# A change to a kernel

A Trainium2 kernel in Tile. Each change is traced through the code before it is run; then its result is given, and at the end why.

## The inputs

From the reference program:

~~~python
kernel_name = 'mk_sandwich_d1_jaxref_r2_320b6b'
_drawn_inputs = setup_inputs
def setup_inputs(seed: int=0):
    np.random.seed(seed)
    _w = jnp.asarray
    def _L0_attn_setup():
        import jax, jax.numpy as jnp
        import numpy as np
        D_MODEL = 512
        NUM_HEADS = 16
        HEAD_DIM = D_MODEL // NUM_HEADS
        ALPHA = 1.0
        key = jax.random.key(seed)
        ks = jax.random.split(key, 9)
        B, T, D = (2, 1024, D_MODEL)
        s = 1.0 / np.sqrt(D)
        inp = {'x': jax.random.normal(ks[0], (B, T, D), dtype=jnp.float32), 'Wq': jax.random.uniform(ks[1], (D, D), jnp.float32, -s, s), 'bq': jax.random.uniform(ks[2], (D,), jnp.float32, -s, s), 'Wk': jax.random.uniform(ks[3], (D, D), jnp.float32, -s, s), 'bk': jax.random.uniform(ks[4], (D,), jnp.float32, -s, s), 'Wv': jax.random.uniform(ks[5], (D, D), jnp.float32, -s, s), 'bv': jax.random.uniform(ks[6], (D,), jnp.float32, -s, s), 'Wo': jax.random.uniform(ks[7], (D, D), jnp.float32, -s, s), 'bo': jax.random.uniform(ks[8], (D,), jnp.float32, -s, s)}
        return inp
    _L0_attn_in = _L0_attn_setup()
    def _L0_ffn_setup():
        import jax, jax.numpy as jnp
        import numpy as np
        IN_FEATURES = 512
        ACT_BITS = 4
        def _hadamard(size: int) -> np.ndarray:
            h = np.array([[1.0]], dtype=np.float64)
            while h.shape[0] < size:
                h = np.block([[h, h], [h, -h]])
            return (h / np.sqrt(size)).astype(np.float32)
        def _quantize_activations(x, bits=ACT_BITS):
            pos = 2 ** (bits - 1) - 1
            neg = 2 ** (bits - 1)
            scale = jnp.clip(jnp.max(jnp.abs(jax.lax.stop_gradient(x)), axis=-1, keepdims=True), 1e-05) / pos
            q = jnp.clip(jnp.round(x / scale), -neg, pos) * scale
            return x + jax.lax.stop_gradient(q - x)
        def _ternary_quantize_ste(w):
            scale = jnp.clip(jnp.mean(jnp.abs(jax.lax.stop_gradient(w)), axis=1, keepdims=True), 1e-05)
            n = w / scale
            tern = jnp.where(n > 0.5, 1.0, jnp.where(n < -0.5, -1.0, 0.0))
            q = tern * scale
            return w + jax.lax.stop_gradient(q - w)
        key = jax.random.key(seed)
        k1, k2 = jax.random.split(key)
        x = jax.random.normal(k1, (8, 4096, IN_FEATURES), dtype=jnp.float32)
        bound = 1.0 / np.sqrt(IN_FEATURES)
        weight = jax.random.uniform(k2, (512, IN_FEATURES), dtype=jnp.float32, minval=-bound, maxval=bound)
        return {'x': x, 'weight': weight}
    _L0_ffn_in = _L0_ffn_setup()
    _d = {'L0_attn_x': _L0_attn_in['x'], 'L0_attn_Wq': _L0_attn_in['Wq'], 'L0_attn_bq': _L0_attn_in['bq'], 'L0_attn_Wk': _L0_attn_in['Wk'], 'L0_attn_bk': _L0_attn_in['bk'], 'L0_attn_Wv': _L0_attn_in['Wv'], 'L0_attn_bv': _L0_attn_in['bv'], 'L0_attn_Wo': _L0_attn_in['Wo'], 'L0_attn_bo': _L0_attn_in['bo'], 'L0_ffn_weight': _L0_ffn_in['weight']}
    _x0 = _d['L0_attn_x']
    _d['L0_attn_x'] = jax.random.normal(jax.random.fold_in(jax.random.key(seed), 1), (8, 1024, 512), dtype=_x0.dtype)
    del _x0
    return _d
def setup_inputs(seed=0):
    import zlib
    import numpy as np
    out = dict(_drawn_inputs(seed))
    spreads = {}
    factors = {}
    for name, (base, spread) in spreads.items():
        noise = np.random.default_rng([zlib.crc32(name.encode()), seed]).standard_normal(out[name].shape)
        drawn = base * np.exp(spread * noise) if base else spread * noise
        out[name] = jnp.asarray(drawn.astype(out[name].dtype))
    for name, factor in factors.items():
        out[name] = (out[name] * factor).astype(out[name].dtype)
    return out
~~~

## The kernel

This version passes the check below. Parts that the changes do not touch are left out, as marked.

~~~python
import math
from contextlib import ExitStack
import concourse.bass as bass
import concourse.tile as tile
from concourse import mybir
from concourse.masks import make_identity
from concourse._compat import with_exitstack
F32 = mybir.dt.float32
BF16 = mybir.dt.bfloat16
I32 = mybir.dt.int32
AF = mybir.ActivationFunctionType
ALU = mybir.AluOpType
AX = mybir.AxisListType
P = 128
B, T, D = 8, 1024, 512
H, HD = 16, 32
KD = D // P
CT = 512
NCHUNK = T // CT
TPC = CT // P
HPG = P // HD
NG = H // HPG
EPS = 1e-5
SCALE_MIN = 1e-5
QPOS = 7.0
MASKED = -3.0e38
ROUND = 12582912.0
ROOT_HD = math.sqrt(HD)
SLACK = 1.01
BAND_LIMIT = 12.5
NORM, REST = 4, 14
# ... lines 32 to 47 left out
):
    nc = tc.nc
    PSUM = bass.MemoryType.PSUM
    xf = x.rearrange("b t d -> (b t) d")
    of = out.rearrange("b t d -> (b t) d")
    const = ctx.enter_context(tc.tile_pool(name="const", bufs=1))
    ident = const.tile([P, P], F32, name="ident")
    make_identity(nc, ident)
    ident_bf = const.tile([P, P], BF16, name="ident_bf")
    nc.vector.tensor_copy(ident_bf, ident)
    neghalf = const.tile([P, TPC], F32, name="neghalf")
    nc.gpsimd.memset(neghalf, -0.5)
    round_col = const.tile([P, 1], F32, name="round_col")
    nc.gpsimd.memset(round_col, ROUND)
    half1 = const.tile([P, 1], F32, name="half1")
    nc.gpsimd.memset(half1, 0.5)
    ones = const.tile([P, P], F32, name="ones")
    nc.gpsimd.memset(ones, 1.0)
    decay_cols = const.tile([P, 2, 2], F32, name="decay_cols")
# ... lines 67 to 76 left out
    head_rows = const.tile([P, HD], BF16, name="head_rows")
# ... lines 78 to 80 left out
    bq_sb = const.tile([P, KD], F32, name="bq_sb")
    bk_sb = const.tile([P, KD], F32, name="bk_sb")
    bvT_sb = const.tile([P, KD], F32, name="bvT_sb")
    had_sb = const.tile([P, P], F32, name="had_sb")
    had0_sb = const.tile([P, P], F32, name="had0_sb")
    bqk_step = const.tile([P, 2, 2], F32, name="bqk_step")
    bo2 = const.tile([P, D], F32, name="bo2")
    allmax = const.tile([P, 1], F32, name="allmax")
    nc.gpsimd.memset(allmax, 0.0)
    ternT = const.tile([P, KD, D], BF16, name="ternT")
    wscale_row = const.tile([P, D], F32, name="wscale_row")
    def rstd_of(small, var, n, name):
        r = small.tile([P, n], F32, tag=f"rstd{n}", name=name)
        nc.gpsimd.tensor_scalar(r, var, EPS, None, ALU.add)
        nc.gpsimd.tensor_tensor(r, r, neghalf[:, :n], ALU.pow)
        return r
    def stats(small, src, name):
        st = small.tile([P, 6], F32, tag="st", name=f"st_{name}")
        mv = small.tile([P, 2], F32, tag="mv", name=f"mv_{name}")
        nc.vector.bn_stats(st, src)
        nc.vector.bn_aggr(mv, st)
        return mv
    def norm_in(pools, row0, xnT, t, name):
        xc = pools.row.tile([P, D], F32, tag="xc", name=f"xc_{name}", bufs=2)
# ... lines 105 to 108 left out
        xn = pools.row.tile([P, D], F32, tag="xn", name=f"xn_{name}", bufs=1)
        nmr = pools.small.tile([P, 1], F32, tag="nmr", name=f"nmr_{name}")
        nc.gpsimd.tensor_scalar(nmr, mv[:, 0:1], r, -1.0, ALU.mult, ALU.mult)
        yield
        nc.scalar.activation(xn, xc, AF.Identity, bias=nmr, scale=r)
        yield
        pt = pools.ps_m.tile([P, KD, P], F32, tag="pm", name=f"xnT_ps_{name}")
# ... lines 116 to 119 left out
    def project(pools, name, lhs, rhs):
        ps = pools.ps_m.tile([P, D], F32, tag="pm", name=f"{name}_ps")
        for k in range(KD):
            nc.tensor.matmul(ps, lhs(k), rhs(k), start=(k == 0), stop=(k == KD - 1))
        return ps
    def project_qk(pools, which, w, bias_sb, dst, xnT, o, n):
        osl = slice(o * P, (o + 1) * P)
        ps = project(pools, f"{which}_{n}_{o}", lambda k: w[:, k, osl], lambda k: xnT[:, k, :])
        nc.scalar.activation(dst[:, o, :], ps, AF.Identity, bias=bias_sb[:, o : o + 1])
    def project_v(pools, w, v, xnT, t, n):
        tsl = slice(t * P, (t + 1) * P)
        ps = project(pools, f"v_{n}_{t}", lambda k: xnT[:, k, tsl], lambda k: w[:, k, :])
        nc.scalar.copy(v[:, t, :], ps)
    def rest(pools, n, row0, oT):
        row, small = pools.row, pools.small
        xr = row.tile([P, D], F32, tag="xr", name=f"xr_{n}", bufs=2)
        nc.sync.dma_start(xr, xf[row0, :])
        yield
        ps = project(pools, f"o_{n}", oT, lambda k: wo_sb[:, k, :])
        yield
        y = row.tile([P, D], F32, tag="y", name=f"y_{n}", bufs=1)
# ... lines 141 to 143 left out
        ca = small.tile([P, 1], F32, tag="ca", name=f"ca_{n}")
        nc.gpsimd.tensor_scalar(ca, mva[:, 0:1], ra, -1.0, ALU.mult, ALU.mult)
        yield
        x1 = row.tile([P, D], F32, tag="x1", name=f"x1_{n}", bufs=3)
        nc.vector.scalar_tensor_tensor(x1, y, ra, xr, ALU.mult, ALU.add)
        half = D // 2
        u = row.tile([P, D], F32, tag="u", name=f"u_{n}", bufs=1)
# ... lines 151 to 153 left out
        w = row.tile([P, 2, 2, P], F32, tag="w", name=f"w_{n}", bufs=1)
# ... lines 155 to 157 left out
        pt = pools.ps_m.tile([P, KD, P], F32, tag="pm", name=f"wT_ps_{n}")
        for k in range(KD):
            nc.tensor.transpose(pt[:, k, :], w[:, k // 2, k % 2, :], ident)
        wT = row.tile([P, KD, P], F32, tag="wT", name=f"wT_{n}", bufs=1)
        nc.scalar.copy(wT, pt)
        yield
        xh = pools.ps_m.tile([P, D], F32, tag="pm", name=f"h_{n}_ps")
# ... lines 165 to 172 left out
        var = small.tile([P, 1], F32, tag="var", name=f"var_{n}")
# ... lines 174 to 176 left out
        rb = small.tile([P, 1], F32, tag="rstd1", name=f"rstd_b_{n}")
# ... lines 178 to 180 left out
        sc = small.tile([P, 1], F32, tag="sc", name=f"sc_{n}")
        nc.vector.tensor_reduce(sc, xh, AX.X, ALU.max, apply_absolute_value=True)
        yield
        nc.vector.tensor_scalar(sc, sc, rb, SCALE_MIN, ALU.mult, ALU.max)
        isc = small.tile([P, 1], F32, tag="isc", name=f"isc_{n}")
# ... lines 186 to 188 left out
        qf = row.tile([P, D], F32, tag="qf", name=f"qf_{n}", bufs=1)
        nc.scalar.activation(qf, xh, AF.Identity, bias=round_col, scale=isc)
        qi = row.tile([P, D], BF16, tag="qi", name=f"qi_{n}", bufs=1)
        nc.vector.tensor_scalar(qi, qf, ROUND, QPOS, ALU.subtract, ALU.min)
        yield
        pq = pools.ps_m.tile([P, KD, P], BF16, tag="pm", name=f"qiT_ps_{n}")
        for k in range(KD):
            nc.tensor.transpose(pq[:, k, :], qi[:, k * P : (k + 1) * P], ident_bf)
        qiT = row.tile([P, KD, P], BF16, tag="qiT", name=f"qiT_{n}", bufs=1)
# ... lines 198 to 201 left out
        y2 = row.tile([P, D], F32, tag="y2", name=f"y2_{n}", bufs=2)
# ... lines 203 to 206 left out
        cc = small.tile([P, 1], F32, tag="cc", name=f"cc_{n}")
# ... lines 208 to 216 left out
    class Banks:
        def __init__(self, pool):
            self.pool, self.turn, self.named = pool, 0, None
        def tile(self, shape, dtype, tag, name):
            at, self.named = self.turn if self.named is None else self.named, None
            self.turn = (at + 1) % 3
            return self.pool.tile(shape, dtype, tag=f"{tag}{at}", name=name)
    def band():
        es = ExitStack()
        pools = Pools()
        pools.row = es.enter_context(tc.tile_pool(name="row", bufs=2))
        pools.small = es.enter_context(tc.tile_pool(name="small", bufs=4))
        big = es.enter_context(tc.tile_pool(name="big", bufs=2))
        wts = es.enter_context(tc.tile_pool(name="wts", bufs=1))
        pools.ps_m = Banks(es.enter_context(tc.tile_pool(name="ps_m", bufs=1, space=PSUM)))
        ps_s = es.enter_context(tc.tile_pool(name="ps_s", bufs=1, space=PSUM))
        ps_a = es.enter_context(tc.tile_pool(name="ps_a", bufs=1, space=PSUM))
        small, row = pools.small, pools.row
        class Chunk:
            def __init__(self, at):
                self.at = at
                self.b, self.c = divmod(at, NCHUNK)
                self.n = f"{self.b}_{self.c}"
                self.rests = []
        def norm_tile(ch, t):
            if t == 0:
                ch.xnT = big.tile([P, KD, CT], F32, tag="xnT", name=f"xnT_{ch.n}")
            r0 = ch.b * T + ch.c * CT + t * P
            return norm_in(pools, slice(r0, r0 + P), ch.xnT, t, f"{ch.n}_{t}")
        def norms_of(ch, which, srcs):
            ps = pools.ps_m.tile([P, CT], F32, tag="pm", name=f"n{which}_{ch.n}")
            for g, sq in enumerate(srcs):
                nc.tensor.matmul(
                    ps[g * HD : (g + 1) * HD, :], head_rows, sq, start=True, stop=True
                )
            return ps
        def largest_of(ch, which, ps):
            m = small.tile([P, 1], F32, tag=f"m{which}", name=f"m{which}_{ch.n}")
            nc.vector.tensor_reduce(m, ps, AX.X, ALU.max)
            return m
        def squares(ch, which, src):
            sq = row.tile([P, KD, CT], BF16, tag="sq", name=f"sq{which}_{ch.n}", bufs=1)
            for o in range(0, KD, 2):
                nc.scalar.activation(sq[:, o : o + 2, :], src[:, o : o + 2, :], AF.Square)
            return [sq[:, o, :] for o in range(KD)]
        HB = 2
        HW = HB * P
        class Weight:
            def __init__(self, w, name):
                self.w, self.name = w, name
                self.a11, self.a12 = w[:, :HB, :HW], w[:, HB:, :HW]
                self.a21, self.a22 = w[:, :HB, HW:], w[:, HB:, HW:]
            def combine(self):
                made = []
                for i in (1, 2, 4):
                    made.append(wts.tile([P, HB, HW], F32, name=f"{self.name}_s{i}"))
                s1, s2, s4 = made
                nc.gpsimd.tensor_tensor(s1, self.a21, self.a22, ALU.add)
                nc.gpsimd.tensor_tensor(s2, s1, self.a11, ALU.subtract)
                nc.gpsimd.tensor_tensor(s4, self.a12, s2, ALU.subtract)
                self.parts = {1: self.a11, 2: self.a12, 3: s4, 5: s1, 6: s2}
            def replace(self, engine=nc.gpsimd):
                engine.tensor_tensor(self.a21, self.a11, self.a21, ALU.subtract)
                engine.tensor_scalar(self.a22, self.a22, -1.0, None, ALU.mult)
                self.parts.update({4: self.a22, 7: self.a21})
        class Projections:
            ORDER = (1, 2, 6, 7, 5, 4, 3)
            def __init__(self, ch, before):
                self.ch, self.before, self.done, self.undrained = ch, before, 0, []
                ch.qT = big.tile([P, KD, CT], F32, tag="qT", name=f"qT_{ch.n}")
                ch.kT = big.tile([P, KD, CT], F32, tag="kT", name=f"kT_{ch.n}")
                ch.v = big.tile([P, TPC, D], F32, tag="v", name=f"v_{ch.n}")
            def combine(self, which, engine=nc.gpsimd):
                x = self.ch.xnT
                b11, b12 = x[:, :HB, :HW], x[:, :HB, HW:]
                b21, b22 = x[:, HB:, :HW], x[:, HB:, HW:]
                if which == 0:
                    t = big.tile([P, KD, HB, HW], F32, tag="T", name=f"T_{self.ch.n}", bufs=1)
                    self.t = t
                    engine.tensor_tensor(t[:, 0], b12, b11, ALU.subtract)
                    engine.tensor_tensor(t[:, 1], b22, t[:, 0], ALU.subtract)
                    self.parts = {1: b11, 2: b21, 3: b22, 5: t[:, 0], 6: t[:, 1]}
                elif which == 1:
                    nc.gpsimd.tensor_tensor(self.t[:, 2], b22, b12, ALU.subtract)
                    self.parts[7] = self.t[:, 2]
                else:
                    nc.gpsimd.tensor_tensor(self.t[:, 3], self.t[:, 1], b21, ALU.subtract)
                    self.parts[4] = self.t[:, 3]
            def product(self):
                kind, at = divmod(self.done, len(self.ORDER))
                self.done += 1
                which = self.ORDER[at]
                name = f"{'qkv'[kind]}{which}_{ch.n}"
                w, x = weights[kind].parts[which], self.parts[which]
                ps = pools.ps_m.tile([P, HB, HW], F32, tag="pm", name=f"{name}_ps")
                for o in range(HB):
                    osl = slice(o * P, (o + 1) * P)
                    for i in range(HB):
                        a, b = (x, w) if kind == 2 else (w, x)
                        nc.tensor.matmul(
                            ps[:, o, :], a[:, i, osl], b[:, i, :], start=(i == 0), stop=(i == HB - 1)
                        )
                self.undrained.append((kind, which, ps, name))
            def drain(self):
                ch = self.ch
                kind, which, ps, name = self.undrained.pop(0)
                dst = (ch.qT, ch.kT, ch.v)[kind]
                lo, hi = slice(0, HB), slice(HB, KD)
                left, right = slice(0, HW), slice(HW, 2 * HW)
                c11, c22 = dst[:, lo, left], dst[:, hi, right]
                c12, c21 = dst[:, lo, right], dst[:, hi, left]
                if kind == 2:
                    c12, c21 = c21, c12
                if which == 1:
                    self.u = row.tile([P, HB, HW], F32, tag="u2", name=f"u2_{name}", bufs=2)
                    if kind == 2:
                        nc.scalar.copy(self.u, ps)
                    else:
                        for o in range(HB):
                            nc.scalar.activation(
                                self.u[:, o, :],
                                ps[:, o, :],
                                AF.Identity,
                                bias=(bq_sb, bk_sb)[kind][:, o : o + 1],
                            )
                elif which == 2:
                    nc.vector.tensor_tensor(c11, ps, self.u, ALU.add)
                elif which == 6:
                    nc.vector.tensor_tensor(self.u, ps, self.u, ALU.add)
                elif which == 7:
                    self.u3 = row.tile([P, HB, HW], F32, tag="u3", name=f"u3_{name}", bufs=1)
                    if kind == 2:
                        nc.vector.tensor_tensor(self.u3, ps, self.u, ALU.add)
                    else:
                        for o in range(HB):
                            nc.vector.scalar_tensor_tensor(
                                self.u3[:, o, :],
                                ps[:, o, :],
                                bqk_step[:, kind, o : o + 1],
                                self.u[:, o, :],
                                ALU.add,
                                ALU.add,
                            )
                elif which == 5:
                    nc.vector.tensor_tensor(c22, ps, self.u3, ALU.add)
                    nc.vector.tensor_tensor(self.u, ps, self.u, ALU.add)
                elif which == 4:
                    nc.vector.tensor_tensor(c21, ps, self.u3, ALU.add)
                else:
                    nc.vector.tensor_tensor(c12, ps, self.u, ALU.add)
            def square(self):
                ch = self.ch
                self.sq = squares(ch, "k", ch.kT) if self.done >= 14 else squares(ch, "q", ch.qT)
            def bound(self):
                self.which = "q" if self.done < 14 else "k"
                self.norms = norms_of(self.ch, self.which, self.sq)
            def largest(self):
                if self.which == "q":
                    self.ch.mq = largest_of(self.ch, "q", self.norms)
                else:
                    self.ch.mk = largest_of(self.ch, "k", self.norms)
                    self.multiply()
            def multiply(self):
                ch, before = self.ch, self.before
                if ch.c:
                    mk = small.tile([P, 1], F32, tag="mkb", name=f"mkb_{ch.n}")
                    nc.vector.tensor_tensor(mk, ch.mk, before.mk, ALU.max)
                    mb = small.tile([P, 1], F32, tag="mb", name=f"mb_{ch.n}")
                    nc.vector.tensor_tensor(mb, ch.mq, before.mq, ALU.max)
                    nc.vector.tensor_tensor(mb, mb, mk, ALU.mult)
                    nc.vector.tensor_tensor(allmax, allmax, mb, ALU.max)
                else:
                    mk = ch.mk
                m2 = small.tile([P, 1], F32, tag="m2", name=f"m2_{ch.n}")
                nc.vector.tensor_tensor(m2, ch.mq, mk, ALU.mult)
                self.diag = diagonal(m2, ch.n)
            def shift(self):
                ch = self.ch
                shift = small.tile([P, 1], F32, tag="shift", name=f"shift_{ch.n}")
                nc.gpsimd.tensor_tensor(shift, spread_max(self.diag, ch.n), half1, ALU.pow)
                nc.gpsimd.tensor_scalar(shift, shift, -SLACK, -0.5, ALU.mult, ALU.add)
                nc.gpsimd.tensor_scalar(shift, shift, ROUND, None, ALU.add)
                nc.gpsimd.tensor_scalar(shift, shift, ROUND, None, ALU.subtract)
                ch.bias = small.tile([P, 2, 2], F32, tag="bias", name=f"bias_{ch.n}")
                nc.gpsimd.tensor_scalar(ch.bias, decay_cols, shift, None, ALU.add)
        def diagonal(col, n):
            diag = row.tile([P, P], F32, tag="diag", name=f"diag_{n}", bufs=1)
            nc.vector.tensor_scalar(diag, ident, col, None, ALU.mult)
            return diag
        def spread_max(diag, n):
            ps = pools.ps_m.tile([P, P], F32, tag="pm", name=f"m_ps_{n}")
            nc.tensor.matmul(ps, ones, diag, start=True, stop=True)
            m = small.tile([P, 1], F32, tag="spread", name=f"spread_{n}")
            nc.vector.tensor_reduce(m, ps, AX.X, ALU.max)
            return m
        class Unit:
            def __init__(self, ch, before, u):
                self.ch, self.before = ch, before
                self.half, self.g = divmod(u, NG)
                self.oT = ch.oT[self.half]
                self.n = f"{ch.n}_{self.half}_{self.g}"
                self.first = ch.c == 0 and self.half == 0
            def keys(self, which):
                m = 2 * self.half + which
                return (self.before, TPC - 1) if m < 0 else (self.ch, m)
            PARTS = ((0, 0, 2 * P, P), (-1, 0, P, 0), (1, P, P, 3 * P))
            HALF = P // 2
            HALVES = (
                (0, 0, 0, 3), (0, 1, 1, 3), (1, 0, 2, 2), (-1, 1, 0, 2), (-1, 0, 0, 1), (1, 1, 3, 1),
            )
            def parts(self):
                return [p for p in self.PARTS if not (self.first and p[0] < 0)]
            def scores(self):
# ... lines 430 to 448 left out
                pr = big.tile([P, HPG, 2, 2, P], F32, tag="pr", name=f"pr_{self.n}")
# ... lines 450 to 461 left out
            def mask(self):
                own = self.pr[:, :, :, 1, :]
                nc.gpsimd.affine_select(
                    out=own,
                    in_=own,
                    compare_op=ALU.is_ge,
                    fill=0.0,
                    base=0,
                    pattern=[[0, HPG], [0, 2], [1, P]],
                    channel_multiplier=-1,
                )
            def add_keys(self, engine=nc.gpsimd):
                self.both = big.tile([P, HPG, 2, P], F32, tag="both", name=f"both_{self.n}", bufs=1)
                pr, r0 = self.pr, 1 if self.first else 0
                engine.tensor_tensor(
                    self.both[:, :, r0:], pr[:, :, r0:, 0, :], pr[:, :, r0:, 1, :], ALU.add
                )
                if self.first:
                    nc.gpsimd.tensor_copy(self.both[:, :, 0], pr[:, :, 0, 1, :])
            def values(self):
                av = ps_a.tile([P, 2, 2 * P], F32, tag="av", name=f"av_{self.n}")
                pr = self.pr.rearrange("p h r o c -> p h (r o c)")
                parts = self.parts()
                for at_part, (which, qc, w, sc) in enumerate(parts):
                    kc, at = self.keys(which)
                    for hh in range(HPG):
                        h = self.g * HPG + hh
                        nc.tensor.matmul(
# ... lines 490 to 492 left out
                            start=(at_part == 0),
                            stop=(at_part == len(parts) - 1),
                            skip_group_check=True,
                        )
                for hh in range(HPG):
                    nc.tensor.matmul(
                        av[hh * HD : (hh + 1) * HD, 1, :],
                        ones[:, :HD],
                        self.both[:, hh].rearrange("p r c -> p (r c)"),
                        start=True,
                        stop=True,
                        skip_group_check=True,
                    )
                self.av = av
            def divide(self):
                av = self.av
                nblk = 2 * P // HD
                st = row.tile([P, nblk, HD], F32, tag="st", name=f"sumT_{self.n}", bufs=1)
                nc.vector.transpose(st.rearrange("p b c -> p (b c)"), av[:, 1, :])
                rc = small.tile([P, nblk], F32, tag="rc", name=f"rc_{self.n}")
                nc.vector.reciprocal(rc, st[:, :, 0])
                rn = row.tile([P, nblk, HD], F32, tag="rn", name=f"rn_{self.n}", bufs=1)
                nc.vector.transpose(rn, rc.unsqueeze(2).to_broadcast([P, nblk, HD]))
                nc.vector.tensor_tensor(
                    self.oT[:, self.g, :], av[:, 0, :], rn.rearrange("p b c -> p (b c)"), ALU.mult
                )
        s = ps_s.tile([P, HPG, 4 * P], F32, name="s")
# ... lines 520 to 522 left out
        def start_rest(ch, t):
            half, tt = divmod(t, 2)
            oT = ch.oT[half]
            r0 = ch.b * T + ch.c * CT + t * P
            return rest(
                pools,
                f"{ch.n}_{t}",
                slice(r0, r0 + P),
                lambda k: oT[:, k, tt * P : (tt + 1) * P],
            )
        x0 = big.tile([P, TPC, D], F32, tag="pr", name="x0")
        for t in range(TPC):
            nc.sync.dma_start(x0[:, t, :], xf[t * P : (t + 1) * P, :])
        ahead_norms = [norm_tile(chunks[1], t) for t in range(TPC)]
        for g in ahead_norms[:2]:
            next(g)
        wq_sb, wk_sb, wv_sb, wf_sb = load_weights(wts, big)
        weights = [Weight(w, n) for w, n in ((wq_sb, "wq"), (wk_sb, "wk"), (wv_sb, "wv"))]
        warm = ps_a.tile([P, 2, 2 * P], F32, tag="av", name="warm")
        for i in range(16):
            nc.tensor.matmul(warm[:, 0, :P], ones, ones, start=True, stop=True)
        ch = chunks[0]
        ch.xnT = big.tile([P, KD, CT], F32, tag="xnT", name=f"xnT_{ch.n}")
        ch.kT = big.tile([P, KD, CT], F32, tag="kT", name=f"kT_{ch.n}")
        ch.qT = big.tile([P, KD, CT], F32, tag="qT", name=f"qT_{ch.n}")
        ch.v = big.tile([P, TPC, D], F32, tag="v", name=f"v_{ch.n}")
        made = []
        def made_of(t):
            mv = stats(small, x0[:, t, :], f"x0_{t}")
            made.append((mv, rstd_of(small, mv[:, 1:2], 1, f"rstd_x0_{t}")))
        def normalised(t):
            mv, r = made[t]
            xn = row.tile([P, D], F32, tag="x1", name=f"xn_{ch.n}_{t}", bufs=3)
            nc.vector.tensor_scalar(xn, x0[:, t, :], mv[:, 0:1], r, ALU.subtract, ALU.mult)
            made[t] = xn
        def transposed(t):
            pt = pools.ps_m.tile([P, KD, P], F32, tag="pm", name=f"xnT_ps_{ch.n}_{t}")
            for k in range(KD):
                nc.tensor.transpose(pt[:, k, :], made[t][:, k * P : (k + 1) * P], ident)
            nc.scalar.copy(ch.xnT[:, :, t * P : (t + 1) * P], pt)
        def squares_of_q(o0, o1):
            nc.scalar.activation(sqq[:, o0:o1, :], ch.qT[:, o0:o1, :], AF.Square)
        made_of(0)
        made_of(1)
        normalised(0)
        made_of(2)
        normalised(1)
        made_of(3)
        normalised(2)
        transposed(0)
        first = Projections(ch, None)
        prep = prepare(pools, wf_sb)
        ahead_steps = {0: "01", 1: "02", 2: "0", 3: "132", 4: "1", 5: "23", 6: "2", 7: "3", 8: "3"}
        for i in range(3 * KD):
            if i % 2 or not i:
                for t in ahead_steps.get(i, ""):
                    next(ahead_norms[int(t)])
            which, o = divmod(i, KD)
            if which == 0:
                project_v(pools, wv_sb, ch.v, ch.xnT, o, ch.n)
            elif which == 1:
                project_qk(pools, "k", wk_sb, bk_sb, ch.kT, ch.xnT, o, ch.n)
            else:
                project_qk(pools, "q", wq_sb, bq_sb, ch.qT, ch.xnT, o, ch.n)
            if i == 0:
                transposed(1)
                normalised(3)
                transposed(2)
            elif i == 1:
                transposed(3)
            elif i == KD - 1:
                prepare_q(wq_sb)
                nc.gpsimd.tensor_tensor(bqk_step[:, 0], bq_sb[:, HB:], bq_sb[:, :HB], ALU.subtract)
                nc.gpsimd.tensor_tensor(bqk_step[:, 1], bk_sb[:, HB:], bk_sb[:, :HB], ALU.subtract)
                weights[2].combine()
                weights[2].replace()
                weights[1].combine()
            elif i == 2 * KD - 1:
                weights[0].combine()
                weights[1].replace()
                sqk = squares(ch, "k", ch.kT)
                sqq = row.tile([P, KD, CT], BF16, tag="sq", name=f"sqq_{ch.n}", bufs=1)
            elif i == 2 * KD:
                ch.mk = largest_of(ch, "k", norms_of(ch, "k", sqk))
            elif i == 2 * KD + 2:
                squares_of_q(0, HB)
            if i and i % 2 == 0:
                for t in ahead_steps.get(i, ""):
                    next(ahead_norms[int(t)])
            if i in (KD, 6, 2 * KD):
                next(prep)
        squares_of_q(HB, KD)
        next(prep)
        next(prep)
        ch.mq = largest_of(ch, "q", norms_of(ch, "q", [sqq[:, o, :] for o in range(KD)]))
        first.multiply()
        next(prep)
        first.shift()
        next(prep)
        weights[0].replace(nc.vector)
        def steps(gen, count):
            for _ in range(count):
                if gen is not None:
                    next(gen)
        def ahead(gens):
            held = None
            for g in gens:
                next(g)
                if held:
                    yield held
                held = g
            yield held
            while True:
                yield None
        norms_due = ahead(norm_tile(ch, t) for ch in chunks[2:] for t in range(TPC))
        rests_due = ahead(start_rest(ch, t) for ch in chunks for t in range(TPC))
        def bank(at):
            pools.ps_m.named = at
        held, one, two = 0, 1, 2
        unit = None
        rest_a = rest_b = None
        for at, ch in enumerate(chunks[:-1]):
            before = chunks[at - 1] if ch.c else None
            nxt = chunks[at + 1]
            proj = Projections(nxt, ch if nxt.c else None)
            ch.oT = [
                big.tile([P, NG, 2 * P], F32, tag="oT", name=f"oT_{ch.n}_{half}")
                for half in range(2)
            ]
            for u in range(0, 2 * NG, 2):
                new = Unit(ch, before, u)
                new.scores()
                if u == 0:
                    proj.combine(0, nc.gpsimd if at else nc.vector)
                if unit:
                    unit.values()
# ... lines 659 to 665 left out
                bank(one)
                proj.product()
                proj.drain()
                norm = next(norms_due)
                steps(norm, 1)
                bank(two)
                proj.product()
                proj.drain()
                rest_b = rest_a
                bank(held)
# ... lines 676 to 739 left out
        ch, before = chunks[-1], chunks[-2]
        ch.oT = [
            big.tile([P, NG, 2 * P], F32, tag="oT", name=f"oT_{ch.n}_{half}") for half in range(2)
# ... lines 743 to 818 left out
    def general():
        es = ExitStack()
        pools = Pools()
        pools.row = es.enter_context(tc.tile_pool(name="g_row", bufs=2))
        pools.small = es.enter_context(tc.tile_pool(name="g_small", bufs=4))
        big = es.enter_context(tc.tile_pool(name="g_big", bufs=2))
        pools.ps_m = es.enter_context(tc.tile_pool(name="g_ps_m", bufs=3, space=PSUM))
        ps_s = es.enter_context(tc.tile_pool(name="g_ps_s", bufs=2, space=PSUM))
        ps_a = es.enter_context(tc.tile_pool(name="g_ps_a", bufs=1, space=PSUM))
        small, row = pools.small, pools.row
        gw = es.enter_context(tc.tile_pool(name="g_w", bufs=1))
        wq_sb, wk_sb, wv_sb = (
            load_weight(w, n, nc.sync, gw) for w, n in ((wqT, "g_wq"), (wkT, "g_wk"), (wvT, "g_wv"))
        )
        prepare_q(wq_sb, False)
        decay = big.tile([P, T], F32, name="decay", bufs=1)
# ... lines 835 to 850 left out
        def attention(ib, qT, kTs, vs):
# ... lines 852 to 854 left out
            sums = small.tile([P, H], F32, tag="sums", name=f"g_sums_{ib}")
            av = ps_a.tile([P, NG, P], F32, tag="av", name=f"g_av_{ib}")
            for g in range(NG):
                prs = []
                mx = small.tile([P, HPG], F32, tag="mx", name=f"g_mx_{ib}_{g}")
                for hh in range(HPG):
                    hsl = slice(hh * HD, (hh + 1) * HD)
                    s = ps_s.tile([P, T], F32, tag="s", name=f"g_s_{ib}_{g}_{hh}")
# ... lines 863 to 871 left out
                    pr = row.tile([P, T], F32, tag="pr", name=f"g_pr_{ib}_{g}_{hh}", bufs=5)
# ... lines 873 to 893 left out
                for jb in range(nb):
                    pt = pools.ps_m.tile([P, HPG, P], F32, tag="pm", name=f"g_pT_ps_{ib}_{g}_{jb}")
                    for hh in range(HPG):
                        nc.tensor.transpose(pt[:, hh, :], prs[hh][:, jb * P : (jb + 1) * P], ident)
                    prT = row.tile([P, HPG, P], F32, tag="prT", name=f"g_prT_{ib}_{g}_{jb}", bufs=3)
# ... lines 899 to 909 left out
            rsw = row.tile([P, H, HD], F32, tag="rsw", name=f"g_rsw_{ib}", bufs=1)
            nc.vector.tensor_copy(rsw, sums.unsqueeze(2).to_broadcast([P, H, HD]))
            rp = pools.ps_m.tile([P, NG, P], F32, tag="pm", name=f"g_rp_{ib}")
# ... lines 913 to 920 left out
            rn = row.tile([P, NG, P], F32, tag="rn", name=f"g_rn_{ib}", bufs=1)
            nc.scalar.copy(rn, rp)
            oT = row.tile([P, NG, P], F32, tag="oT", name=f"g_oT_{ib}", bufs=2)
            nc.vector.tensor_tensor(oT, av, rn, ALU.mult)
            return oT
        with tc.For_i(0, B, 1) as b:
            kTs, vs = [], []
            for c in range(NCHUNK):
                n = f"g_{c}"
                xnT = big.tile([P, KD, CT], F32, tag="xnT", name=f"xnT_{n}", bufs=1)
                for t in range(TPC):
                    row0 = bass.ds(b * T + (c * CT + t * P), P)
                    for _ in norm_in(pools, row0, xnT, t, f"{n}_{t}"):
                        pass
                qT = big.tile([P, KD, CT], F32, tag="qT", name=f"qT_{n}", bufs=1)
                kT = big.tile([P, KD, CT], F32, tag="kT", name=f"kT_{n}")
                v = big.tile([P, TPC, D], F32, tag="v", name=f"v_{n}")
                kTs.append(kT)
                vs.append(v)
                for o in range(KD):
                    project_qk(pools, "k", wk_sb, bk_sb, kT, xnT, o, n)
                    project_qk(pools, "q", wq_sb, bq_sb, qT, xnT, o, n)
                for t in range(TPC):
                    project_v(pools, wv_sb, v, xnT, t, n)
                for t in range(TPC):
                    ib = c * TPC + t
                    oT = attention(ib, qT, kTs, vs)
                    for _ in rest(
                        pools, f"g_{ib}", bass.ds(b * T + ib * P, P), lambda k: oT[:, k, :]
# ... lines 950 to 952 left out
    def load_weight(w, name, dma, pool, tag=None, whole=True):
        s = pool.tile([P, KD, D], F32, name=name, **({"tag": tag} if tag else {}))
        if whole:
            dma.dma_start(s, w.rearrange("(k p) d -> p k d", p=P))
            return s
        for k in range(KD):
            dma.dma_start(s[:, k, :], w[k * P : (k + 1) * P, :])
        return s
    wo_sb = const.tile([P, KD, D], F32, name="wo_sb")
    def load_weights(wts, big):
        wv_sb = load_weight(wvT, "wv_sb", nc.scalar, wts, whole=False)
        nc.scalar.dma_start(bk_sb, bk)
        nc.scalar.dma_start(bq_sb, bq)
        wk_sb = load_weight(wkT, "wk_sb", nc.sync, wts)
        wq_sb = load_weight(wqT, "wq_sb", nc.sync, wts)
        wf_sb = load_weight(wf, "wf_sb", nc.sync, big, "pr")
        nc.sync.dma_start(wo_sb, woT.rearrange("(k p) d -> p k d", p=P))
        nc.sync.dma_start(bvT_sb, bv.rearrange("(k p) -> p k", p=P))
        nc.sync.dma_start(bo2, bo.partition_broadcast(P))
        nc.sync.dma_start(had_sb, had[0:P, 0:P])
        return wq_sb, wk_sb, wv_sb, wf_sb
    def prepare_q(wq_sb, bias=True):
        for k in range(KD):
            nc.scalar.mul(wq_sb[:, k, :], wq_sb[:, k, :], 1.0 / ROOT_HD)
        if bias:
            nc.gpsimd.tensor_scalar(bq_sb, bq_sb, 1.0 / ROOT_HD, None, ALU.mult)
    def prepare(pools, wf_sb):
        row, w = pools.row, wf_sb
        ws = const.tile([P, KD], F32, name="wscale")
        nc.vector.tensor_reduce(ws, w, AX.X, ALU.add, apply_absolute_value=True)
        nc.vector.tensor_scalar(ws, ws, 1.0 / D, SCALE_MIN, ALU.mult, ALU.max)
        hi = const.tile([P, KD], F32, name="wscale_hi")
        lo = const.tile([P, KD], F32, name="wscale_lo")
        nc.vector.tensor_scalar(hi, ws, 0.5, None, ALU.mult)
        nc.vector.tensor_scalar(lo, ws, -0.5, None, ALU.mult)
        diag = row.tile([P, KD, P], F32, tag="u", name="wdiag", bufs=1)
        def ternary(k):
            below = row.tile([P, D], F32, tag="y", name=f"below_{k}", bufs=1)
            nc.vector.tensor_scalar(below, w[:, k, :], lo[:, k : k + 1], None, ALU.is_lt)
            tern = row.tile([P, D], BF16, tag=("qi", "qiT")[k % 2], name=f"tern_{k}", bufs=1)
            nc.vector.scalar_tensor_tensor(
                tern, w[:, k, :], hi[:, k : k + 1], below, ALU.is_gt, ALU.subtract
            )
            nc.vector.tensor_scalar(
                diag[:, k, :], ident, ws[:, k : k + 1], 1.0 / QPOS, ALU.mult, ALU.mult
            )
            return tern
        def transposed(k, tern):
            pt = pools.ps_m.tile([P, KD, P], BF16, tag="pm", name=f"ternT_ps_{k}")
            for i in range(KD):
                nc.tensor.transpose(pt[:, i, :], tern[:, i * P : (i + 1) * P], ident_bf)
            nc.vector.tensor_copy(ternT[:, :, k * P : (k + 1) * P], pt)
        terns = [ternary(k) for k in range(2)]
        yield
        for k in range(2):
            transposed(k, terns[k])
        terns += [ternary(k) for k in range(2, KD)]
        yield
        nc.vector.tensor_copy(had0_sb, had_sb)
        nc.vector.memset(had0_sb[:, 0:1], 0.0)
        bvw = row.tile([P, KD, P], F32, tag="wT", name="bvw", bufs=1)
        nc.vector.tensor_copy(bvw, bvT_sb.unsqueeze(2).to_broadcast([P, KD, P]))
        yield
        pr = pools.ps_m.tile([P, D], F32, tag="pm", name="wscale_ps")
        nc.tensor.matmul(pr, ones, diag.rearrange("p k q -> p (k q)"), start=True, stop=True)
        nc.vector.tensor_copy(wscale_row, pr)
        yield
        for k in range(2, KD):
            transposed(k, terns[k])
        yield
        ps = pools.ps_m.tile([P, D], F32, tag="pm", name="bo2_ps")
        for k in range(KD):
            nc.tensor.matmul(
                ps, bvw[:, k, :], wo_sb[:, k, :], start=(k == 0), stop=(k == KD - 1)
            )
            if k == KD // 2 - 1:
                yield
        nc.vector.tensor_tensor(bo2, ps, bo2, ALU.add)
        yield
    ok = const.tile([P, 1], I32, name="ok")
    with tc.manual_schedule():
# ... lines 1034 to 1037 left out
def _hadamard(size):
    import numpy as np
    h = np.array([[1.0]], dtype=np.float64)
    while h.shape[0] < size:
        h = np.block([[h, h], [h, -h]])
    return (h / np.sqrt(size)).astype(np.float32)
def kernel(**inputs):
    import numpy as np
# ... lines 1046 to 1063 left out
    for name, a in given.items():
        a = np.ascontiguousarray(a)
        arrays[f"in_{name}"] = a
        args.append(
            nc.dram_tensor(f"in_{name}", a.shape, mybir.dt.from_np(a.dtype), kind="ExternalInput").ap()
        )
    args.append(nc.dram_tensor("out_0", (B, T, D), F32, kind="ExternalOutput").ap())
    with tile.TileContext(nc) as tc:
        sandwich_kernel(tc, *args)
    r = run_bass_kernel_spmd(nc, [arrays], core_ids=[0])
    return r.results[0]["out_0"]
~~~

## The check

Each version is built for the chip and then run in the instruction-level simulator with its race detector on. The run must end, and the outputs must be finite and agree with the reference within bounds. A version can fail by a data race, a semaphore race, a deadlock, NaN or inf, wrong values, a read of memory that it has not written, or a refusal by the build. The simulator fills memory that was never written with NaN and refuses most reads of bytes that still belong to an earlier tile. Tile gives a tile its slot at its first write; tiles of one tag take their slots in the order in which the code first writes them, while other ready work may be reordered; a deadlock over slots is found when the kernel is built. The race detector takes semaphore waits and drains, with what follows from them, as order. Queue order serves between TensorE's matmuls and transposes, except in the row-tile case below; on another engine it does not order a compute instruction's write after an earlier compute instruction's read, whatever the distance. It also counts as data races, when nothing orders them, two engines on one PSUM bank and 32-partition quadrant, reads included; two matmuls from different row tiles of one tiling mode into one bank and quadrant; and two Pool instructions in which different Q7 cores both read or both write the same 16 partitions, the cores being counted from each operand's start partition. A wait on an engine's compute instruction covers its earlier compute instructions. Most reads of SBUF or PSUM bytes last written under another tensor's name are refused, padding included.

## Change 1, to the kernel above

~~~diff
--- before.py
+++ after.py
@@ -297,10 +297,10 @@
                     engine.tensor_tensor(t[:, 1], b22, t[:, 0], ALU.subtract)
                     self.parts = {1: b11, 2: b21, 3: b22, 5: t[:, 0], 6: t[:, 1]}
                 elif which == 1:
-                    nc.gpsimd.tensor_tensor(self.t[:, 2], b22, b12, ALU.subtract)
+                    engine.tensor_tensor(self.t[:, 2], b22, b12, ALU.subtract)
                     self.parts[7] = self.t[:, 2]
                 else:
-                    nc.gpsimd.tensor_tensor(self.t[:, 3], self.t[:, 1], b21, ALU.subtract)
+                    engine.tensor_tensor(self.t[:, 3], self.t[:, 1], b21, ALU.subtract)
                     self.parts[4] = self.t[:, 3]
             def product(self):
                 kind, at = divmod(self.done, len(self.ORDER))
@@ -543,9 +543,7 @@
             nc.tensor.matmul(warm[:, 0, :P], ones, ones, start=True, stop=True)
         ch = chunks[0]
         ch.xnT = big.tile([P, KD, CT], F32, tag="xnT", name=f"xnT_{ch.n}")
-        ch.kT = big.tile([P, KD, CT], F32, tag="kT", name=f"kT_{ch.n}")
-        ch.qT = big.tile([P, KD, CT], F32, tag="qT", name=f"qT_{ch.n}")
-        ch.v = big.tile([P, TPC, D], F32, tag="v", name=f"v_{ch.n}")
+        first = Projections(ch, None)
         made = []
         def made_of(t):
             mv = stats(small, x0[:, t, :], f"x0_{t}")
@@ -560,8 +558,8 @@
             for k in range(KD):
                 nc.tensor.transpose(pt[:, k, :], made[t][:, k * P : (k + 1) * P], ident)
             nc.scalar.copy(ch.xnT[:, :, t * P : (t + 1) * P], pt)
-        def squares_of_q(o0, o1):
-            nc.scalar.activation(sqq[:, o0:o1, :], ch.qT[:, o0:o1, :], AF.Square)
+        def squares_of(dst, blocks, cols):
+            nc.scalar.activation(dst[:, blocks, cols], ch.qT[:, blocks, cols], AF.Square)
         made_of(0)
         made_of(1)
         normalised(0)
@@ -570,56 +568,72 @@
         made_of(3)
         normalised(2)
         transposed(0)
-        first = Projections(ch, None)
         prep = prepare(pools, wf_sb)
-        ahead_steps = {0: "01", 1: "02", 2: "0", 3: "132", 4: "1", 5: "23", 6: "2", 7: "3", 8: "3"}
-        for i in range(3 * KD):
-            if i % 2 or not i:
-                for t in ahead_steps.get(i, ""):
-                    next(ahead_norms[int(t)])
-            which, o = divmod(i, KD)
-            if which == 0:
-                project_v(pools, wv_sb, ch.v, ch.xnT, o, ch.n)
-            elif which == 1:
-                project_qk(pools, "k", wk_sb, bk_sb, ch.kT, ch.xnT, o, ch.n)
-            else:
-                project_qk(pools, "q", wq_sb, bq_sb, ch.qT, ch.xnT, o, ch.n)
-            if i == 0:
+        def go(*which):
+            for t in which:
+                next(ahead_norms[t])
+        for t in range(TPC):
+            if t == 0:
+                go(0, 1)
+            elif t == 1:
+                go(0, 2)
+            elif t == 3:
+                go(1, 3, 2)
+            project_v(pools, wv_sb, ch.v, ch.xnT, t, ch.n)
+            if t == 0:
                 transposed(1)
                 normalised(3)
                 transposed(2)
-            elif i == 1:
+                weights[1].combine()
+            elif t == 1:
                 transposed(3)
-            elif i == KD - 1:
                 prepare_q(wq_sb)
+                weights[1].replace()
                 nc.gpsimd.tensor_tensor(bqk_step[:, 0], bq_sb[:, HB:], bq_sb[:, :HB], ALU.subtract)
                 nc.gpsimd.tensor_tensor(bqk_step[:, 1], bk_sb[:, HB:], bk_sb[:, :HB], ALU.subtract)
-                weights[2].combine()
-                weights[2].replace()
-                weights[1].combine()
-            elif i == 2 * KD - 1:
+            elif t == 2:
+                go(0)
+                for kind in range(3):
+                    first.combine(kind, nc.vector)
+            else:
                 weights[0].combine()
-                weights[1].replace()
-                sqk = squares(ch, "k", ch.kT)
-                sqq = row.tile([P, KD, CT], BF16, tag="sq", name=f"sqq_{ch.n}", bufs=1)
-            elif i == 2 * KD:
+                weights[0].replace()
+                next(prep)
+        kinds = len(Projections.ORDER)
+        first.done = kinds
+        for i in range(kinds):
+            first.product()
+            first.drain()
+            if i in (0, 2, 4):
+                go((1, 2, 3)[i // 2])
+            elif i in (1, 3):
+                go((2, 3)[i // 2])
+            next(prep)
+        sqk = squares(ch, "k", ch.kT)
+        first.done = 0
+        sqq = row.tile([P, KD, CT], BF16, tag="sq", name=f"sqq_{ch.n}", bufs=1)
+        for i in range(kinds):
+            first.product()
+            first.drain()
+            if i == 1:
                 ch.mk = largest_of(ch, "k", norms_of(ch, "k", sqk))
-            elif i == 2 * KD + 2:
-                squares_of_q(0, HB)
-            if i and i % 2 == 0:
-                for t in ahead_steps.get(i, ""):
-                    next(ahead_norms[int(t)])
-            if i in (KD, 6, 2 * KD):
+            elif i == 4:
+                squares_of(sqq, slice(0, HB), slice(0, HW))
+            elif i == 5:
+                squares_of(sqq, slice(HB, KD), slice(0, CT))
+            if i == 0:
                 next(prep)
-        squares_of_q(HB, KD)
+        squares_of(sqq, slice(0, HB), slice(HW, CT))
+        weights[2].combine()
+        weights[2].replace()
         next(prep)
         next(prep)
         ch.mq = largest_of(ch, "q", norms_of(ch, "q", [sqq[:, o, :] for o in range(KD)]))
         first.multiply()
         next(prep)
+        go(3)
         first.shift()
         next(prep)
-        weights[0].replace(nc.vector)
         def steps(gen, count):
             for _ in range(count):
                 if gen is not None:
@@ -979,55 +993,78 @@
     def prepare(pools, wf_sb):
         row, w = pools.row, wf_sb
         ws = const.tile([P, KD], F32, name="wscale")
-        nc.vector.tensor_reduce(ws, w, AX.X, ALU.add, apply_absolute_value=True)
+        below = row.tile([P, D], F32, tag="y", name="absolute", bufs=1)
+        for k in range(KD):
+            nc.scalar.activation(below, w[:, k, :], AF.Abs, accum_out=ws[:, k : k + 1])
         nc.vector.tensor_scalar(ws, ws, 1.0 / D, SCALE_MIN, ALU.mult, ALU.max)
         hi = const.tile([P, KD], F32, name="wscale_hi")
         lo = const.tile([P, KD], F32, name="wscale_lo")
         nc.vector.tensor_scalar(hi, ws, 0.5, None, ALU.mult)
         nc.vector.tensor_scalar(lo, ws, -0.5, None, ALU.mult)
         diag = row.tile([P, KD, P], F32, tag="u", name="wdiag", bufs=1)
-        def ternary(k):
+        belows, terns = {}, {}
+        yield
+        def less(k):
             below = row.tile([P, D], F32, tag="y", name=f"below_{k}", bufs=1)
             nc.vector.tensor_scalar(below, w[:, k, :], lo[:, k : k + 1], None, ALU.is_lt)
+            belows[k] = below
+        def ternary(k):
             tern = row.tile([P, D], BF16, tag=("qi", "qiT")[k % 2], name=f"tern_{k}", bufs=1)
             nc.vector.scalar_tensor_tensor(
-                tern, w[:, k, :], hi[:, k : k + 1], below, ALU.is_gt, ALU.subtract
+                tern, w[:, k, :], hi[:, k : k + 1], belows[k], ALU.is_gt, ALU.subtract
             )
             nc.vector.tensor_scalar(
                 diag[:, k, :], ident, ws[:, k : k + 1], 1.0 / QPOS, ALU.mult, ALU.mult
             )
-            return tern
-        def transposed(k, tern):
+            terns[k] = tern
+        def transposed(k):
             pt = pools.ps_m.tile([P, KD, P], BF16, tag="pm", name=f"ternT_ps_{k}")
             for i in range(KD):
-                nc.tensor.transpose(pt[:, i, :], tern[:, i * P : (i + 1) * P], ident_bf)
+                nc.tensor.transpose(pt[:, i, :], terns[k][:, i * P : (i + 1) * P], ident_bf)
             nc.vector.tensor_copy(ternT[:, :, k * P : (k + 1) * P], pt)
-        terns = [ternary(k) for k in range(2)]
-        yield
-        for k in range(2):
-            transposed(k, terns[k])
-        terns += [ternary(k) for k in range(2, KD)]
-        yield
+        less(0)
+        yield
+        ternary(0)
+        yield
+        less(1)
+        yield
+        ternary(1)
+        transposed(0)
+        yield
+        less(2)
+        yield
+        ternary(2)
+        transposed(1)
+        yield
+        less(3)
+        bvw = row.tile([P, D], F32, tag="wT", name="bvw", bufs=1)
+        nc.gpsimd.tensor_scalar(bvw, wo_sb[:, 0, :], bvT_sb[:, 0:1], None, ALU.mult)
+        for k in range(1, KD):
+            more = row.tile([P, D], F32, tag="w", name=f"bvw_{k}", bufs=1)
+            nc.gpsimd.tensor_scalar(more, wo_sb[:, k, :], bvT_sb[:, k : k + 1], None, ALU.mult)
+            nc.gpsimd.tensor_tensor(bvw, bvw, more, ALU.add)
+        yield
+        ternary(3)
         nc.vector.tensor_copy(had0_sb, had_sb)
         nc.vector.memset(had0_sb[:, 0:1], 0.0)
-        bvw = row.tile([P, KD, P], F32, tag="wT", name="bvw", bufs=1)
-        nc.vector.tensor_copy(bvw, bvT_sb.unsqueeze(2).to_broadcast([P, KD, P]))
         yield
         pr = pools.ps_m.tile([P, D], F32, tag="pm", name="wscale_ps")
         nc.tensor.matmul(pr, ones, diag.rearrange("p k q -> p (k q)"), start=True, stop=True)
         nc.vector.tensor_copy(wscale_row, pr)
         yield
+        ps = pools.ps_m.tile([P, D], F32, tag="pm", name="bo2_ps")
+        nc.tensor.matmul(ps, ones, bvw, start=True, stop=True)
+        nc.vector.tensor_tensor(bo2, ps, bo2, ALU.add)
+        yield
+        pt = pools.ps_m.tile([P, 2, KD, P], BF16, tag="pm", name="ternT_ps_2")
         for k in range(2, KD):
-            transposed(k, terns[k])
-        yield
-        ps = pools.ps_m.tile([P, D], F32, tag="pm", name="bo2_ps")
-        for k in range(KD):
-            nc.tensor.matmul(
-                ps, bvw[:, k, :], wo_sb[:, k, :], start=(k == 0), stop=(k == KD - 1)
-            )
-            if k == KD // 2 - 1:
-                yield
-        nc.vector.tensor_tensor(bo2, ps, bo2, ALU.add)
+            for i in range(KD):
+                nc.tensor.transpose(
+                    pt[:, k - 2, i, :], terns[k][:, i * P : (i + 1) * P], ident_bf
+                )
+        yield
+        for k in range(2, KD):
+            nc.vector.tensor_copy(ternT[:, :, k * P : (k + 1) * P], pt[:, k - 2])
         yield
     ok = const.tile([P, 1], I32, name="ok")
     with tc.manual_schedule():
~~~

### Trace

1. The hunks, in order.
   - `combine`: kinds 1 and 2 take `engine` (tag `T`, slices 2 and 3).
   - Chunk 0: `first = Projections(ch, None)` now makes `qT`, `kT`, `v`.
   - `squares_of(dst, blocks, cols)` replaces `squares_of_q`.
   - Start-up loop: four `project_v`, then seven products for k and seven for q through `first`. `ahead_norms`, `prep`, the weight combines and the squares (tags `sq`, `u2`, `u3`, `pm0..2`) are placed anew.
   - `prepare`: the absolute sum moves to ScalarE with `accum_out`; `less` and `ternary` are split (tags `y`, `qi`, `qiT`); `bvw` is formed on Pool (tags `wT`, `w`); there is one bo2 matmul; `ternT_ps_2` is one double tile.

2. Are `kT`, `qT`, `v` the same objects everywhere? `ch.kT = big.tile(...)` stands in `Projections.__init__`, run once before any write. The old code ran it a second time over unwritten tiles. `project_v(..., ch.v, ...)` reads the attribute later, so it writes the tile that attention reads.

3. Generator count for `prep`. The new yields are: after `lo` and `wdiag` (1), `less(0)` (2), `ternary(0)` (3), `less(1)` (4), `ternary(1)` with `transposed(0)` (5), `less(2)` (6), `ternary(2)` with `transposed(1)` (7), `less(3)` and `bvw` (8), `ternary(3)` and `had0_sb` (9), wscale (10), bo2 (11), transposes (12), copies (13). The calls are one at t=3, seven in the k loop, one at q `i == 0`, two after `weights[2].replace()`, one after `multiply`, one after `shift`: 13. Neither StopIteration nor unfinished work follows.

4. Generator count for `ahead_norms`. Two `next(g)` come first, for 0 and 1. Norm 0 adds t=0, 1, 2: four in all. Norm 1 adds t=0, t=3, i=0: four. Norm 2 has t=1, t=3, i=1, i=2: four. Norm 3 has t=3, i=3, i=4 and the last `go(3)`: four. The old table also gives each four. Lines 105-108 and 116-119 are left out; the printed body puts `xn` between two yields and the transposes after the second.
   With `xn` at `bufs=1`, can a later norm write `xn` before an earlier one has transposed? Taking `xn` as the third call and the transposes as the fourth, which the old order (0, 0, 1, 1, 2, 2, 3, 3) fits, the new late calls run norm 0 at t=1 and t=2, norm 1 at t=3 and i=0, norm 2 at i=1 and i=2, norm 3 at i=4 and the end. Each pair finishes before the next begins. For `xc` (`bufs=2`), norm 2 starts in `go(0, 2)` behind norm 0's third call, and norm 3 in `go(1, 3, 2)` behind norm 1's.

5. Weights. `weights[1].combine()` at t=0 reads the original `a21`, `a22`; `replace()` at t=1 overwrites them after `s1`, `s2`, `s4`, both on Pool under Tile's dependencies. `prepare_q(wq_sb)` at t=1 scales wq before `weights[0].combine()` at t=3. `bqk_step` follows the bias scaling within `prepare_q`. `weights[2].replace()` changes wv in place only after all four `project_v` calls were written, so the tracked write-after-read holds. Every key 1 to 7 of `parts` exists before its product.

6. Inputs to the products. `first.combine(kind, nc.vector)` stands at t=2; the last xnT block is written by `transposed(3)` at t=1. Kind 0 writes slices 0 and 1, kind 1 slice 2, kind 2 slice 3 from slice 1. Each is [128, 2, 256], two SBUF inputs starting at partition 0, legal on VectorE. Chunk 1 writes tag `T` only after both loops here, so its single slot can be released.

7. Products by hand. `first.done = 7` gives kind 1, at 0: which 1. The middle trip, done=10, gives which 7; the last, done=13, gives which 3. Then `first.done = 0` runs kind 0 through done=6. Each `ps` is 2×256×4 = 2048 bytes, one bank, and is drained at once. `u2` is made at which 1 and last read at which 3; `u3` is made at which 7 and last read at which 4. Q's `u3` therefore follows k's last reader. The drains are those chunk 1 uses, with the right bias per kind.
   `product` takes `ch.n` from the enclosing scope, so names such as `q1_0_0_ps` recur when the first main-loop trip projects chunk 1 with `ch = chunks[0]`. Would a repeated name be refused? Slots go by tag, and a tile made in a loop under its variable name repeats that name routinely. Readers hold tile objects, so no operand is redirected by the spelling.

8. Is every element of `sqq` written from finished q? At i=4, which 1, 2, 6, 7, 5 are drained; c11 (blocks 0:2, columns 0:256) was written at which 2, and that is the part squared. At i=5, which 4 is drained; c21 is complete and c22 came from which 5, so blocks 2:4 over all columns are ready. After the loop, which 3 has given c12, and blocks 0:2, columns 256:512 are squared. The three writes tile [4, 512] exactly. `sqk` in the same single `sq` slot is read by `norms_of` at q `i == 1`, ahead of the first `sqq` write at i=4, so the slot frees without a cycle.

9. `prepare` slots. `absolute` is rewritten four times on ScalarE and released before `below_0`. Tag `y`: `less(1)` follows `ternary(0)`, `less(2)` follows `ternary(1)`, `less(3)` follows `ternary(2)`. Tag `qi`: tern_2 is written at stage 7, tern_0's transposes at stage 5. Tag `qiT`: tern_3 at stage 9, tern_1's transposes at stage 7. In each case the previous reader is earlier in program order.
   `accum_out=ws[:, k : k + 1]` fills four F32 columns, one per call. The Trainium skill's page "ScalarE activation tables: per-element evaluation and per-set limits" says the accumulator output sums the fp32 results along the free dimension, so each column is the sum of |w| for its row, all read only after the fourth call. The scale by 1/D follows unchanged.

10. The bias fold. Old: sum over k and p of bv[k·128+p]·wo[k·128+p, d]. New: `bvw[p, d]` sums over k on Pool, and the `ones` matmul sums over p into all 128 rows: the same value. Operands are SBUF F32 with [P, 1] pointer scalars, as `nmr` uses on Pool. `more` is 2048 bytes, equal to `w` ([128, 2, 2, 128] F32), and each add reads it before the next write. wo_sb and bvT_sb are loaded in `load_weights` earlier. The bo2 add takes one PSUM input.

11. Is the held tile a slot cycle? `ternT_ps_2` is 2×4×128×2 = 2048 bytes, one bank, taken at stage 12 and copied at stage 13. Between them `go(3)` takes one transpose tile on the printed path and `spread_max` another. With rotation modulo 3 these are the two other banks; the held bank is not asked for again before its copies. Each bf16 transpose writes 128 elements at an even, 4-byte-aligned run, and none accumulates, so one bank holds all eight. The copy layout `pt[:, k - 2]` is [128, 4, 128], matching `ternT[:, :, k*P:...]`.

12. `wf_sb` and `x0` hold the two `pr` slots; the last `wf_sb` read is `ternary(3)`, stage 9, before the first `scores`. `diag` column 3 is also written there, before the wscale matmul at stage 10. The `general` branch reads only finished constants.

13. Weighing. No certain fault was found. The riskiest new access is the two-step `ternT_ps_2`, held across a norm step and `shift`; it closes because only two `pm` tiles come between and `at = ... % 3` sends them to other banks. The left-out norm lines and the repeated names are the remaining doubts. For q and k, chunk 0 now uses the same product scheme as the later chunks, with comparable rounding. The forecast is a pass.

Verdict before the run: it passes the check (chance of passing: 83 in 100).

### Result

The version passed the check. It also gave the right result on a Trainium2 chip.

## Why change 1 passed

A near version deadlocked:

~~~text
DeadlockException: Deadlock detected!
Tile xc_1_0_2_753 (needed by I-754, InstDMACopy from kernel.py::105) is waiting for a slot of tag 'xc' of pool 'row' (bufs=2); all of that tag's slots are held by xc_1_0_0_607, xc_1_0_1_609.
Tile ternT_ps_3_547 (needed by I-548, InstMatmult from kernel.py::1022) is waiting for a slot of tag 'pm2' of pool 'ps_m' (bufs=1); all of that tag's slots are held by bo2_ps_528.
If the tiles on a line above must be live at the same time, raise bufs= for their tag or give some of them another tag.
  line 1101, in kernel: with tile.TileContext(nc) as tc:
~~~

From that version to this one:

~~~diff
--- before.py
+++ after.py
@@ -632,4 +632,5 @@
         first.multiply()
         next(prep)
+        go(3)
         first.shift()
         next(prep)
@@ -1027,4 +1028,14 @@
         yield
         less(1)
+        yield
+        ternary(1)
+        transposed(0)
+        yield
+        less(2)
+        yield
+        ternary(2)
+        transposed(1)
+        yield
+        less(3)
         bvw = row.tile([P, D], F32, tag="wT", name="bvw", bufs=1)
         nc.gpsimd.tensor_scalar(bvw, wo_sb[:, 0, :], bvT_sb[:, 0:1], None, ALU.mult)
@@ -1034,14 +1045,4 @@
             nc.gpsimd.tensor_tensor(bvw, bvw, more, ALU.add)
         yield
-        ternary(1)
-        transposed(0)
-        yield
-        less(2)
-        yield
-        ternary(2)
-        transposed(1)
-        yield
-        less(3)
-        yield
         ternary(3)
         nc.vector.tensor_copy(had0_sb, had_sb)
@@ -1054,9 +1055,15 @@
         ps = pools.ps_m.tile([P, D], F32, tag="pm", name="bo2_ps")
         nc.tensor.matmul(ps, ones, bvw, start=True, stop=True)
-        yield
-        transposed(2)
-        transposed(3)
-        yield
         nc.vector.tensor_tensor(bo2, ps, bo2, ALU.add)
+        yield
+        pt = pools.ps_m.tile([P, 2, KD, P], BF16, tag="pm", name="ternT_ps_2")
+        for k in range(2, KD):
+            for i in range(KD):
+                nc.tensor.transpose(
+                    pt[:, k - 2, i, :], terns[k][:, i * P : (i + 1) * P], ident_bf
+                )
+        yield
+        for k in range(2, KD):
+            nc.vector.tensor_copy(ternT[:, :, k * P : (k + 1) * P], pt[:, k - 2])
         yield
     ok = const.tile([P, 1], I32, name="ok")
~~~

The easiest place to break is a `pm` tile that stays open across `yield`. When no bank is named, `Banks.tile` deals three one-buffer banks in turn through `self.turn = (at + 1) % 3`, so the third later request asks for an open tile's bank again, and the build can deadlock if the tile's reader stands in its engine's queue behind work that needs the new tile.

In the near version, the `bo2_ps` matmul was followed by `yield`, then `transposed(2)` and `transposed(3)`, and only after another `yield` by the add that reads `bo2_ps`. The callers put `norms_of` for q between. From pm2, the next requests are the q norms (pm0), `ternT_ps_2` (pm1) and `ternT_ps_3` (pm2). The message says exactly this: `ternT_ps_3_547` waits for `pm2`, held by `bo2_ps_528`. The freeing add is written later, behind the VectorE copy of `ternT_ps_3`; that this queue order closes the cycle is likely.

Here `nc.vector.tensor_tensor(bo2, ps, bo2, ALU.add)` stands directly after the matmul, and the two transposes share one `ternT_ps_2`. That tile is held across a `yield` too, but only the tile of `go(3)` and that of `spread_max` come between, in the other two banks.

The `xc` line names chunk 2's tiles and is likely a consequence. The near version also gave norm 3 three of its four steps, lacking `go(3)`; what that alone does is not run.

The trace in hindsight. The forecast was right. Step 11 decided it: one tile held, two requests between, three banks; recounted, this holds, and the near version's message shows the same count exceeded. The 13 calls of `prep` and four steps per norm also recount. Step 4 rested on left-out lines of `norm_in` for where the transposes fall, and step 7 guessed from habit that a repeated tile name is accepted; the pass settles both for this version. Step 9's `accum_out` sum and step 10's refolded bias are also settled, by correct values in the simulator and on the chip.

To carry over. When generator steps are reordered around one-buffer PSUM tags dealt in rotation, count, for each tile held across a `yield`, every request from all callers before its last reader. With three banks, the third request asks for the held bank, and the build can deadlock if the reader is written after it, as when the reader stands in its engine's queue behind work that needs the new tile.
